# Reordering the edge-ranking pipeline in `rank_edges`: earlier row one-hots, a split query stage and a separate semaphore for the row buffers

A Trainium2 kernel in raw Bass, reviewed for correctness before it was run.

## The reference

~~~python
import numpy as np
import jax
import jax.numpy as jnp
def _softmax(x, axis=-1):
    return jax.nn.softmax(x, axis=axis)
def _gelu(x):
    return jax.nn.gelu(x, approximate=True)
def _silu(x):
    return jax.nn.silu(x)
def _sigmoid(x):
    return jax.nn.sigmoid(x)
def _layernorm(x, axis=-1, eps=1e-05):
    m = jnp.mean(x, axis=axis, keepdims=True)
    v = jnp.var(x, axis=axis, keepdims=True)
    return (x - m) / jnp.sqrt(v + eps)
def _scatter_add(tgt, idx, src, axis=0):
    return tgt.at[idx].add(src)
def _segment_sum(src, seg, n):
    return jax.ops.segment_sum(src, seg, n)
kernel_name = 'mk_gnn_resnorm_d4_gnn_r64_fb22fd'
def setup_inputs(seed: int=0):
    np.random.seed(seed)
    _w = jnp.asarray
    def _rec_inputs():
        import jax
        import jax.numpy as jnp
        _gk = jax.random.key(seed)
        x = -0.0005121 + 1.001 * jax.random.normal(jax.random.fold_in(_gk, 1), (100000, 64), jnp.float32)
        src = jax.random.randint(jax.random.fold_in(_gk, 2), (25000,), 0, 100000, jnp.int32)
        dst = jax.random.randint(jax.random.fold_in(_gk, 3), (25000,), 0, 100000, jnp.int32)
        _o = jnp.argsort(dst, stable=True)
        src = src[_o]
        dst = dst[_o]
        edge_weight = jax.random.uniform(jax.random.fold_in(_gk, 13), (25000,), jnp.float32, 0.0, 0.999999)
        return (x, src, dst, edge_weight)
    x, src, dst, edge_weight = _rec_inputs()
    def _L0_gnn_setup():
        import jax, jax.numpy as jnp
        import numpy as np
        N_NODES = 50000
        N_EDGES = 12500
        IN_CH = 64
        OUT_CH = 64
        NHEAD = 8
        def _edge_softmax(e, dst, num_nodes):
            mx = jax.ops.segment_max(e, dst, num_segments=num_nodes)
            mx = jax.lax.stop_gradient(mx)
            ex = jnp.exp(e - mx[dst])
            s = jax.ops.segment_sum(ex, dst, num_segments=num_nodes)
            return ex / s[dst]
        key = jax.random.key(seed)
        ks = jax.random.split(key, 10)
        ndata = jax.random.normal(ks[0], (N_NODES, IN_CH), dtype=jnp.float32)
        src = jax.random.randint(ks[1], (N_EDGES,), 0, N_NODES)
        dst = jax.random.randint(ks[2], (N_EDGES,), 0, N_NODES)
        sc = 1.0 / np.sqrt(IN_CH)
        W1 = jax.random.normal(ks[3], (IN_CH, OUT_CH), dtype=jnp.float32) * sc
        b1 = jnp.zeros((OUT_CH,), dtype=jnp.float32)
        W2 = jax.random.normal(ks[4], (IN_CH, OUT_CH), dtype=jnp.float32) * sc
        b2 = jnp.zeros((OUT_CH,), dtype=jnp.float32)
        Wres = jax.random.normal(ks[5], (IN_CH, OUT_CH), dtype=jnp.float32) * sc
        bres = jnp.zeros((OUT_CH,), dtype=jnp.float32)
        m = jnp.ones((3, NHEAD, OUT_CH // NHEAD), dtype=jnp.float32)
        return {'ndata': ndata, 'src': src, 'dst': dst, 'W1': W1, 'b1': b1, 'W2': W2, 'b2': b2, 'Wres': Wres, 'bres': bres, 'm': m}
    _L0_gnn_all = _L0_gnn_setup()
    _L0_gnn_in = {k: v for k, v in _L0_gnn_all.items() if k in ('W1', 'b1', 'W2', 'b2', 'Wres', 'bres', 'm')}
    del _L0_gnn_all
    def _L1_gnn_setup():
        import jax, jax.numpy as jnp
        import numpy as np
        N_NODES = 100000
        N_EDGES = 25000
        F_IN = 64
        F_OUT = 64
        K = 6
        key = jax.random.key(seed)
        k1, k2, k3, k4 = jax.random.split(key, 4)
        x = jax.random.normal(k1, (N_NODES, F_IN), dtype=jnp.float32)
        edge_index = jax.random.randint(k2, (2, N_EDGES), 0, N_NODES, dtype=jnp.int64)
        edge_weight = jax.random.uniform(k3, (N_EDGES,), dtype=jnp.float32)
        W = jax.random.normal(k4, (K, F_IN, F_OUT), dtype=jnp.float32) * (1.0 / np.sqrt(F_IN))
        b = jnp.zeros((F_OUT,), dtype=jnp.float32)
        return {'x': x, 'edge_index': edge_index, 'edge_weight': edge_weight, 'W': W, 'b': b}
    _L1_gnn_all = _L1_gnn_setup()
    _L1_gnn_in = {k: v for k, v in _L1_gnn_all.items() if k in ('W', 'b')}
    del _L1_gnn_all
    def _L2_gnn_setup():
        import jax, jax.numpy as jnp
        import numpy as np
        N_NODES = 100000
        N_EDGES = 18750
        D_FEAT = 64
        key = jax.random.key(seed)
        k1, k2, k3 = jax.random.split(key, 3)
        h = jax.random.normal(k1, (N_NODES, D_FEAT), dtype=jnp.float32)
        edge_src = jax.random.randint(k2, (N_EDGES,), 0, N_NODES, dtype=jnp.int32)
        edge_dst = jax.random.randint(k3, (N_EDGES,), 0, N_NODES, dtype=jnp.int32)
        return {'h': h, 'edge_src': edge_src, 'edge_dst': edge_dst}
    _L2_gnn_all = _L2_gnn_setup()
    _L2_gnn_in = {k: v for k, v in _L2_gnn_all.items() if k in ()}
    del _L2_gnn_all
    def _L3_gnn_setup():
        import jax, jax.numpy as jnp
        import numpy as np
        N_NODES = 50000
        N_EDGES = 12500
        D_IN = 64
        D_HID = 128
        D_OUT = 64
        key = jax.random.key(seed)
        k0, k1, k2, k3 = jax.random.split(key, 4)
        x = jax.random.normal(k0, (N_NODES, D_IN), dtype=jnp.float32)
        edge_index = jax.random.randint(k1, (2, N_EDGES), 0, N_NODES, dtype=jnp.int32)
        W1 = jax.random.normal(k2, (2 * D_IN, D_HID), dtype=jnp.float32) * 0.05
        b1 = jnp.zeros((D_HID,), dtype=jnp.float32)
        W2 = jax.random.normal(k3, (D_HID, D_OUT), dtype=jnp.float32) * 0.05
        b2 = jnp.zeros((D_OUT,), dtype=jnp.float32)
        return {'x': x, 'edge_index': edge_index, 'W1': W1, 'b1': b1, 'W2': W2, 'b2': b2}
    _L3_gnn_all = _L3_gnn_setup()
    _L3_gnn_in = {k: v for k, v in _L3_gnn_all.items() if k in ('W1', 'b1', 'W2', 'b2')}
    del _L3_gnn_all
    return {'x': x, 'src': src, 'dst': dst, 'edge_weight': edge_weight, 'L0_gnn_W1': _L0_gnn_in['W1'], 'L0_gnn_b1': _L0_gnn_in['b1'], 'L0_gnn_W2': _L0_gnn_in['W2'], 'L0_gnn_b2': _L0_gnn_in['b2'], 'L0_gnn_Wres': _L0_gnn_in['Wres'], 'L0_gnn_bres': _L0_gnn_in['bres'], 'L0_gnn_m': _L0_gnn_in['m'], 'L1_gnn_W': _L1_gnn_in['W'], 'L1_gnn_b': _L1_gnn_in['b'], 'L3_gnn_W1': _L3_gnn_in['W1'], 'L3_gnn_b1': _L3_gnn_in['b1'], 'L3_gnn_W2': _L3_gnn_in['W2'], 'L3_gnn_b2': _L3_gnn_in['b2']}
def reference(x, src, dst, edge_weight, L0_gnn_W1, L0_gnn_b1, L0_gnn_W2, L0_gnn_b2, L0_gnn_Wres, L0_gnn_bres, L0_gnn_m, L1_gnn_W, L1_gnn_b, L3_gnn_W1, L3_gnn_b1, L3_gnn_W2, L3_gnn_b2):
    import jax
    import jax.numpy as jnp
    def _L0_gnn_ref(ndata, src, dst, W1, b1, W2, b2, Wres, bres, m):
        import jax, jax.numpy as jnp
        import numpy as np
        N_NODES = 50000
        N_EDGES = 12500
        IN_CH = 64
        OUT_CH = 64
        NHEAD = 8
        def _edge_softmax(e, dst, num_nodes):
            mx = jax.ops.segment_max(e, dst, num_segments=num_nodes)
            mx = jax.lax.stop_gradient(mx)
            ex = jnp.exp(e - mx[dst])
            s = jax.ops.segment_sum(ex, dst, num_segments=num_nodes)
            return ex / s[dst]
        N = ndata.shape[0]
        H = NHEAD
        loop = jnp.arange(N, dtype=src.dtype)
        s = jnp.concatenate([src, loop])
        d = jnp.concatenate([dst, loop])
        mn = jnp.min(ndata, axis=-1, keepdims=True)
        mx = jnp.max(ndata, axis=-1, keepdims=True)
        x = (ndata - mn) / (mx - mn + 1e-05)
        l = (x @ W1 + b1).reshape(N, H, -1)
        r = (x @ W2 + b2).reshape(N, H, -1)
        le = jax.nn.sigmoid(l[s] + l[d])
        re = jax.nn.sigmoid(r[s] + r[d])
        le = _edge_softmax(le, d, N)
        re = _edge_softmax(re, d, N)
        ft_r = jax.ops.segment_sum(r[s] * le, d, num_segments=N)
        ft_l = jax.ops.segment_sum(ft_r[s] * re, d, num_segments=N)
        h = (m[0] * ft_l).reshape(N, -1) + (x @ Wres + bres)
        return h
    def _L1_gnn_ref(x, edge_index, edge_weight, W, b):
        import jax, jax.numpy as jnp
        import numpy as np
        N_NODES = 100000
        N_EDGES = 25000
        F_IN = 64
        F_OUT = 64
        K = 6
        n = x.shape[0]
        row, col = (edge_index[0], edge_index[1])
        deg = jax.ops.segment_sum(edge_weight, row, num_segments=n)
        dis = jnp.where(deg > 0, jax.lax.rsqrt(jnp.maximum(deg, 1e-30)), 0.0)
        norm = -dis[row] * edge_weight * dis[col]
        def prop(t):
            return jax.ops.segment_sum(norm[:, None] * t[col], row, num_segments=n)
        Kc = W.shape[0]
        Tx0 = x
        out = Tx0 @ W[0]
        Tx1 = prop(Tx0)
        out = out + Tx1 @ W[1]
        for k in range(2, Kc):
            Tx2 = 2.0 * prop(Tx1) - Tx0
            out = out + Tx2 @ W[k]
            Tx0, Tx1 = (Tx1, Tx2)
        return jax.nn.relu(out + b)
    def _L2_gnn_ref(h, edge_src, edge_dst):
        import jax, jax.numpy as jnp
        import numpy as np
        N_NODES = 100000
        N_EDGES = 18750
        D_FEAT = 64
        n = h.shape[0]
        ones = jnp.ones(edge_src.shape[0], dtype=h.dtype)
        deg_out = jnp.maximum(jax.ops.segment_sum(ones, edge_src, num_segments=n), 1.0)
        deg_in = jnp.maximum(jax.ops.segment_sum(ones, edge_dst, num_segments=n), 1.0)
        inv_sqrt_out = jax.lax.rsqrt(deg_out)
        inv_sqrt_in = jax.lax.rsqrt(deg_in)
        w = inv_sqrt_out[edge_src] * inv_sqrt_in[edge_dst]
        m = h[edge_src] * w[:, None]
        h_out = jax.ops.segment_sum(m, edge_dst, num_segments=n)
        return h_out
    def _L3_gnn_ref(x, edge_index, W1, b1, W2, b2):
        import jax, jax.numpy as jnp
        import numpy as np
        N_NODES = 50000
        N_EDGES = 12500
        D_IN = 64
        D_HID = 128
        D_OUT = 64
        row, col = (edge_index[0], edge_index[1])
        x_row = x[row]
        x_col = x[col]
        h = jnp.concatenate([x_row, x_col - x_row], axis=1)
        h = jax.nn.relu(h @ W1 + b1)
        h = h @ W2 + b2
        out = jax.ops.segment_max(h, row, num_segments=x.shape[0])
        out = jnp.where(jnp.isfinite(out), out, jnp.zeros_like(out))
        return out
    edge_index = jnp.stack([src, dst])
    x = _layernorm(x + _L0_gnn_ref(x, src, dst, L0_gnn_W1, L0_gnn_b1, L0_gnn_W2, L0_gnn_b2, L0_gnn_Wres, L0_gnn_bres, L0_gnn_m), axis=-1)
    x = _layernorm(x + _L1_gnn_ref(x, edge_index, edge_weight, L1_gnn_W, L1_gnn_b), axis=-1)
    x = _layernorm(x + _L2_gnn_ref(x, src, dst), axis=-1)
    x = _layernorm(x + _L3_gnn_ref(x, edge_index, L3_gnn_W1, L3_gnn_b1, L3_gnn_W2, L3_gnn_b2), axis=-1)
    return x
_drawn_inputs = setup_inputs
def setup_inputs(seed=0):
    import zlib
    import numpy as np
    out = dict(_drawn_inputs(seed))
    spreads = {'L0_gnn_b1': (0.0, 0.8),
     'L0_gnn_b2': (0.0, 0.1),
     'L0_gnn_bres': (0.0, 0.1),
     'L0_gnn_m': (1.0, 0.2),
     'L1_gnn_b': (0.0, 0.1),
     'L3_gnn_b1': (0.0, 0.393),
     'L3_gnn_b2': (0.0, 0.1)}
    factors = {'L0_gnn_W1': 8.0}
    for name, (base, spread) in spreads.items():
        noise = np.random.default_rng([zlib.crc32(name.encode()), seed]).standard_normal(out[name].shape)
        drawn = base * np.exp(spread * noise) if base else spread * noise
        out[name] = jnp.asarray(drawn.astype(out[name].dtype))
    for name, factor in factors.items():
        out[name] = (out[name] * factor).astype(out[name].dtype)
    return out
~~~

## The kernel before

This version passed the check below.

Parts that the change does not touch are left out, as marked.

~~~python
import concourse.bass as bass
from concourse import mybir
from contextlib import ExitStack
FP32 = mybir.dt.float32
I32 = mybir.dt.int32
U32 = mybir.dt.uint32
F16 = mybir.dt.float16
BF16 = mybir.dt.bfloat16
ALU = mybir.AluOpType
ACT = mybir.ActivationFunctionType
AX = mybir.AxisListType
P = 128
D = 64
N = 100000
E = 25000
NT = -(-E // P)
SLOTS = NT * P
CT = 7
NCH = NT // CT
NONE = N
LO = 784
BLK = 4
NBLK = NT // BLK
META = 8
# ... lines 25 to 48 left out
    first = 2 * ((lag + 3) // 2)
    def step(t):
        for d, fn in stages:
            if 0 <= t - d < count:
                fn(t - d, (t - d) // 2, (t - d) % 2)
    for t in range(first - 2):
        step(t)
    before = [ln.base + ln.k for ln in links]
    step(first - 2)
    step(first - 1)
    start = [ln.base + ln.k for ln in links]
    per = [z - a for a, z in zip(before, start)]
    with eng.Fori(first // 2, count // 2) as i:
        for ln, s, n in zip(links, start, per):
            ln.base, ln.k = i * n + (s - first // 2 * n), 0
        for bb in range(2):
            for d, fn in stages:
                b = (bb - d) % 2
                fn(i * 2 + (bb - d), i + (bb - d - b) // 2, b)
    for ln, s, n in zip(links, start, per):
        ln.base, ln.k = s + n * (count // 2 - first // 2), 0
    for t in range(count // 2 * 2, count + lag):
        step(t)
def wait(eng, sem, value):
    if isinstance(value, int) and value <= 0:
        return
    eng.wait_ge(sem, value)
def pass_gate(nc, pool, gate, gates, value):
    pool.wait_ge(gates, value)
    nc.gpsimd.tensor_tensor(gate[:, 0:1], gate[:, 1:2], gate[:, 1:2], ALU.add).then_inc(gates, 1)
class Scope(ExitStack):
    def __init__(self, nc, tag=""):
        super().__init__()
        self.nc, self.tag, self.sems = nc, tag, []
        self.callback(self.clear)
    def sb(self, name, shape, dt=FP32):
        return self.enter_context(self.nc.sbuf_tensor(self.tag + name, shape, dt))
    def ps(self, name, shape, dt=FP32):
        return self.enter_context(self.nc.psum_tensor(self.tag + name, shape, dt))
    def sem(self, name):
        self.sems.append(self.nc.alloc_semaphore(self.tag + name))
        return self.sems[-1]
    def clear(self):
        if self.sems:
            self.nc.clear_and_free_semaphores(self.sems)
            self.nc.all_engine_barrier()
    def block(self):
        return self.enter_context(self.nc.Block())
def constants(nc, c):
    with Scope(nc, "const_") as s:
        io = s.sb("iota_i", [P, LO], I32)
        pi = s.sb("part_i", [P, 1], I32)
        made = s.sem("made")
        piped = s.sem("linked")
        block = s.block()
        @block.gpsimd
        def _(pool):
            link = Link(pool, piped)
            link(pool.iota(io[:, :], pattern=[[1, LO]], base=0, channel_multiplier=0))
            link(pool.iota(pi[:, :], pattern=[[0, 1]], base=0, channel_multiplier=1))
            for t in (c.ident, c.ones, c.tri, c.rank_mask):
                link(pool.memset(t[:, :], 1.0))
            link(pool.affine_select(out=c.ident[:, :], in_=c.ident[:, :], compare_op=ALU.is_equal, fill=0.0,
                                    base=0, pattern=[[-1, P]], channel_multiplier=1))
            link(pool.affine_select(out=c.tri[:, :], in_=c.tri[:, :], compare_op=ALU.is_gt, fill=0.0,
                                    base=0, pattern=[[1, P]], channel_multiplier=-1))
            own = c.rank_mask[:, (BLK - 1) * P:BLK * P]
            link(pool.affine_select(out=own, in_=own, compare_op=ALU.is_gt, fill=0.0,
                                    base=0, pattern=[[-1, P]], channel_multiplier=1))
            pool.nop().then_inc(made, 1)
        @block.vector
        def _(dve):
            dve.wait_ge(made, 1)
            link = Link(dve, s.sem("dve_linked"))
            link(nc.vector.tensor_copy(c.iota16[:, :], io[:, :]))
            link(nc.vector.tensor_copy(c.iota_part[:, :], pi[:, :]))
            link(nc.vector.tensor_copy(c.ident16[:, :], c.ident[:, :]))
            link(nc.vector.memset(c.ones16[:, :], 1.0))
            link(nc.vector.memset(c.w128_16[:, :], 128.0))
def load_edges(nc, c, src, dst, ew):
    full = E // NT
    rest = E - full * NT
    with Scope(nc, "edges_") as s:
        arrived = s.sem("arrived")
        cleared = s.sem("cleared")
        linked = s.sem("linked")
        hi_i = s.sb("hi_i", [P, NT], I32)
        lo_i = s.sb("lo_i", [P, NT], I32)
        block = s.block()
        @block.sync
        def _(sp):
            sp.wait_ge(cleared, 3)
            for a, t in ((src, c.src), (dst, c.dst), (ew, c.ew)):
                sp.dma_start(t[0:full, :], a[0:full * NT].rearrange("(p t) -> p t", t=NT)).then_inc(arrived, 16)
                sp.dma_start(t[full:full + 1, 0:rest], a[full * NT:E].rearrange("(a t) -> a t", a=1)).then_inc(arrived, 16)
        @block.vector
        def _(dve):
            link = Link(dve, linked)
            nc.vector.memset(c.src[:, :], NONE).then_inc(cleared, 1)
            nc.vector.memset(c.dst[:, :], NONE).then_inc(cleared, 1)
            nc.vector.memset(c.ew[:, :], 0.0).then_inc(cleared, 1)
            dve.wait_ge(cleared, 3)
            dve.wait_ge(arrived, 96)
            for v, key, u, g in ((c.src, c.key_s, c.node_s, c.safe_s), (c.dst, c.key_d, c.node_d, c.safe_d)):
                link(nc.vector.tensor_single_scalar(hi_i[:, :], v[:, :], 127, ALU.bitwise_and))
                link(nc.vector.tensor_single_scalar(lo_i[:, :], v[:, :], 7, ALU.logical_shift_right))
                link(nc.vector.tensor_copy(key[:, :, 0], hi_i[:, :]))
                link(nc.vector.tensor_copy(key[:, :, 1], lo_i[:, :]))
                link(nc.vector.tensor_copy(key[:, :, 2], v[:, :]))
                link(nc.vector.scalar_tensor_tensor(out=u[:, :], in0=key[:, :, 0], scalar=float(LO), in1=key[:, :, 1],
                                                    op0=ALU.mult, op1=ALU.add))
                link(nc.vector.tensor_scalar(g[:, :], key[:, :, 2], float(N - 1), None, ALU.min))
def rank_edges(nc, c, key, rank, count, tag):
    H = 512
    with Scope(nc, tag) as s:
        kc = [s.sb(f"keys{b}", [P, BLK, 3]) for b in range(2)]
        oh_hi = [s.sb(f"onehot_hi{b}", [P, BLK, P], BF16) for b in range(2)]
        oh_lo = [s.sb(f"onehot_lo{b}", [P, BLK, LO], BF16) for b in range(2)]
        oh_hiT = [s.sb(f"onehot_hiT{b}", [P, BLK * P], BF16) for b in range(2)]
        diag_hi = s.sb("diag_hi", [P, BLK, P], F16)
        diag_lo = s.sb("diag_lo", [P, BLK, P], F16)
        tab_h = [s.sb(f"count_high{b}", [P, LO], BF16) for b in range(2)]
        tab_l = [s.sb(f"count_low{b}", [P, LO], BF16) for b in range(2)]
        near = [s.sb(f"near{b}", [P, BLK]) for b in range(2)]
        far = s.sb("far", [P, BLK])
        equal = s.sb("equal", [P, BLK * P])
        picked = s.sb("picked", [P, LO])
        run = s.ps("running", [P, 1024])
        got = [s.ps(f"got{k}", [P, 1024]) for k in range(2)]
        row_hi = s.ps("row_hi", [P, 512])
        row_v = s.ps("row_v", [P, 512])
        keys_in, diags, rows, hots, queried, extracted, counted, high, low, dve_l, cleared = (s.sem(n) for n in (
            "keys_in", "diags", "rows", "hots", "queried", "extracted", "counted", "high", "low", "dve_linked", "cleared"))
        block = s.block()
        @block.scalar
        def _(act):
            def diagonals(n, m, b):
                act.wait_ge(keys_in, n + 1)
                wait(act, rows, n)
                for k in range(BLK):
                    nc.scalar.activation(diag_hi[:, k, :], c.ident16[:, :], ACT.Copy, scale=kc[b][:, k, 0:1])
                    last = nc.scalar.activation(diag_lo[:, k, :], c.ident16[:, :], ACT.Copy, scale=kc[b][:, k, 1:2])
                last.then_inc(diags, 1)
            def high_part(n, m, b):
                act.wait_ge(counted, n + 1)
                wait(act, queried, n * BLK)
                nc.scalar.activation(tab_h[b][:, :], run[:, 0:LO], ACT.Copy).then_inc(high, 1)
            staged(act, NBLK, [(0, diagonals), (2, high_part)])
        @block.tensor
        def _(pe):
            pe.wait_ge(cleared, 1)
            for a, z in ((0, H), (H, LO)):
                nc.tensor.matmul(run[:, a:z], tab_h[1][:, 0:P], tab_h[1][:, a:z], start=True, stop=False,
                                 skip_group_check=True)
            def add_counts(n, m, b):
                pe.wait_ge(hots, n + 1)
                wait(pe, low, n)
                for k in range(BLK):
                    for a, z in ((0, H), (H, LO)):
                        last = nc.tensor.matmul(run[:, a:z], oh_hi[b][:, k, :], oh_lo[b][:, k, a:z], start=False, stop=False,
                                                skip_group_check=True)
                last.then_inc(counted, 1)
            def query(n, m, b):
                for k in range(BLK):
                    wait(pe, extracted, n * BLK + k - 1)
                    hot = oh_hiT[b][:, k * P:(k + 1) * P]
                    for a, z in ((0, H), (H, LO)):
                        nc.tensor.matmul(got[k % 2][:, a:z], hot, tab_h[1 - b][:, a:z], start=True, stop=False)
                        last = nc.tensor.matmul(got[k % 2][:, a:z], hot, tab_l[1 - b][:, a:z], start=False, stop=True)
                    last.then_inc(queried, 1)
            def spread(n, m, b):
                pe.wait_ge(diags, n + 1)
                wait(pe, hots, n)
                hi, lo = (d[:, :, :].rearrange("p a b -> p (a b)") for d in (diag_hi, diag_lo))
                nc.tensor.matmul(row_hi[:, :], c.ones16[:, :], hi, start=True, stop=True)
                nc.tensor.matmul(row_v[:, :], c.ones16[:, :], hi, start=True, stop=False)
                nc.tensor.matmul(row_v[:, :], c.w128_16[:, :], lo, start=False, stop=True).then_inc(rows, 1)
            staged(pe, NBLK, [(2, add_counts), (2, query), (0, spread)])
        @block.vector
        def _(dve):
            v = nc.vector
            link = Link(dve, dve_l)
            for b in range(2):
                link(v.memset(tab_l[b][:, :], 0.0))
                link(v.memset(tab_h[b][:, :], 0.0))
            v.memset(picked[:, :], 0.0).then_inc(cleared, 1)
            dve.wait_ge(cleared, 1)
            def take_keys(n, m, b):
                wait(dve, diags, n - 1)
                v.tensor_scalar(kc[b][:, :, :].rearrange("p a b -> p (a b)"),
                                key[:, :, :].rearrange("p a b -> p (a b)")[:, bass.ds(n * (3 * BLK), 3 * BLK)],
                                1.0, None, ALU.mult).then_inc(keys_in, 1)
                dve.wait_ge(keys_in, n + 1)
            def hot_hi(n, m, b):
                wait(dve, counted, n - 1)
                link.go(v.tensor_tensor(oh_hi[b][:, :, :], c.iota16[:, 0:P].unsqueeze(1).to_broadcast([P, BLK, P]),
                                        kc[b][:, :, 0:1].to_broadcast([P, BLK, P]), ALU.is_equal))
            def hot_lo(k):
                return lambda n, m, b: link.go(v.tensor_scalar(oh_lo[b][:, k, :], c.iota16[:, :], kc[b][:, k, 1:2], None,
                                                               ALU.is_equal))
            def hot_rows(n, m, b):
                dve.wait_ge(rows, n + 1)
                link.go(v.tensor_scalar(oh_hiT[b][:, :], row_hi[:, :], c.iota_part[:, :], None, ALU.is_equal))
                for k in range(BLK):
                    w = (k + 1) * P
                    link(v.scalar_tensor_tensor(out=equal[:, 0:w], in0=row_v[:, 0:w], scalar=kc[b][:, k, 2:3],
                                                in1=c.rank_mask[:, BLK * P - w:BLK * P], op0=ALU.is_equal,
                                                op1=ALU.mult, accum_out=near[b][:, k:k + 1]))
                v.tensor_copy(far[:, 0:1], near[b][:, 0:1]).then_inc(hots, 1)
            def extract(k):
                def fn(n, m, b):
                    dve.wait_ge(queried, n * BLK + k + 1)
                    v.tensor_tensor_reduce(out=picked[:, :], in0=got[k % 2][:, 0:LO], in1=oh_lo[b][:, k, :], scale=1.0,
                                           scalar=0.0, op0=ALU.mult, op1=ALU.add,
                                           accum_out=far[:, k:k + 1]).then_inc(extracted, 1)
                    dve.wait_ge(extracted, n * BLK + k + 1)
                return fn
            def low_part(n, m, b):
                link.go(v.tensor_tensor(rank[:, bass.ds(n * BLK, BLK)], near[b][:, :], far[:, :], ALU.add))
                dve.wait_ge(high, n + 1)
                v.tensor_tensor(tab_l[b][:, :], run[:, 0:LO], tab_h[b][:, :], ALU.subtract).then_inc(low, 1)
                dve.wait_ge(low, n + 1)
            staged(dve, NBLK, [(0, take_keys), (1, hot_hi), (1, hot_lo(0)), (2, extract(0)), (1, hot_lo(1)), (2, extract(1)),
                               (1, hot_lo(2)), (2, extract(2)), (1, hot_lo(3)), (2, extract(3)), (2, low_part), (1, hot_rows)],
                   [link])
            link(v.tensor_copy(count[:, :], run[:, 0:LO]))
def node_table(nc, c, table):
    with Scope(nc, "nodes_") as s:
        ones = s.sb("ones", [P, LO])
        incl = s.sb("inclusive", [P, LO])
        has = s.sb("has", [P, LO])
        out = s.sb("entries", [P, LO, 4])
        base = [s.ps(f"base{k}", [P, 1]) for k in range(2)]
        summed = s.sem("summed")
        based = s.sem("based")
        dve_l = s.sem("dve_linked")
        stored = s.sem("stored")
        filled = s.sem("filled")
        block = s.block()
        @block.tensor
        def _(pe):
            for k in range(2):
                pe.wait_ge(summed, k + 1)
                nc.tensor.matmul(base[k][:, :], c.tri[:, :], incl[:, LO - 1:LO], start=True, stop=True).then_inc(based, 1)
        @block.vector
        def _(dve):
            link = Link(dve, dve_l)
            link(nc.vector.memset(ones[:, :], 1.0))
            for k, cnt in enumerate((c.count_s, c.count_d)):
                nc.vector.tensor_tensor_scan(out=incl[:, :], data0=ones[:, :], data1=cnt[:, :], initial=0.0,
                                             op0=ALU.mult, op1=ALU.add).then_inc(summed, 1)
                dve.wait_ge(summed, k + 1)
                dve.wait_ge(based, k + 1)
                link(nc.vector.tensor_scalar(incl[:, :], incl[:, :], base[k][:, :], None, ALU.add))
                link(nc.vector.tensor_tensor(out[:, :, 2 * k], incl[:, :], cnt[:, :], ALU.subtract))
                link(nc.vector.tensor_scalar(has[:, :], cnt[:, :], 0.0, None, ALU.is_gt))
                link(nc.vector.tensor_tensor(out[:, :, 2 * k + 1], incl[:, :], has[:, :], ALU.mult))
            nc.vector.tensor_copy(has[:, 0:1], incl[:, 0:1]).then_inc(filled, 1)
        @block.sync
        def _(sp):
            sp.wait_ge(filled, 1)
            sp.dma_start(table.rearrange("(p a) k -> p a k", p=P), out[:, :, :]).then_inc(stored, 16)
            sp.wait_ge(stored, 16)
class SmallGather:
    def __init__(self, nc, s, job, turn=0, shared=None):
        self.nc, (self.table, self.index, self.rows, self.words) = nc, job
        if shared:
            self.slots, self.got, self.gate, self.staged, self.gathered, self.taken, self.gates = shared
        else:
            self.slots = [s.sb(f"small_stage{b}", [P, CT], I32) for b in range(2)]
            self.got = [s.sb(f"small_rows{b}", [P, CT * self.words]) for b in range(2)]
            self.gate = s.sb("small_gate", [P, 2], I32)
            self.staged, self.gathered, self.taken = (
                [s.sem(f"small_{n}{b}") for b in range(2)] for n in ("staged", "gathered", "taken"))
            self.gates = s.sem("small_gates")
        self.before = turn
    def shared(self):
        return self.slots, self.got, self.gate, self.staged, self.gathered, self.taken, self.gates
    def stage(self, n, m, b):
        wait(self.nc.sync, self.gathered[b], (m + self.before * PAIRS) * (16 * CT))
        self.nc.sync.dma_start(self.slots[b][:, :], self.index[:, bass.ds(n * CT, CT)]).then_inc(self.staged[b], 16)
    def take(self, n, m, b):
        w = CT * self.words
        self.nc.sync.wait_ge(self.gathered[b], (m + self.before * PAIRS + 1) * (16 * CT))
        self.nc.sync.dma_start(self.rows.rearrange("p t k -> p (t k)")[:, bass.ds(n * w, w)],
                               self.got[b][:, :]).then_inc(self.taken[b], 16)
    def end(self, sp):
        for b in range(2):
            sp.wait_ge(self.taken[b], (self.before + 1) * PAIRS * 16)
    def start(self, pool):
        self.nc.gpsimd.memset(self.gate[:, :], 0).then_inc(self.gates, 1)
    def gather(self, n, m, b):
        pool, w = self.nc.gpsimd, self.words
        pool.wait_ge(self.staged[b], (m + self.before * PAIRS + 1) * 16)
        wait(pool, self.taken[b], (m + self.before * PAIRS) * 16)
        pass_gate(self.nc, pool, self.gate, self.gates, n + self.before * NCH + 1)
        for k in range(CT):
            pool.indirect_dma_start(
                out=self.got[b][:, k * w:(k + 1) * w], out_offset=None, in_=self.table[:, :],
                in_offset=bass.IndirectOffsetOnAxis(ap=self.slots[b][:, k:k + 1].bitcast(U32), axis=0),
            ).then_inc(self.gathered[b], 16)
def gather_segments(nc, c, job_s, job_d, x, out, iso):
    with Scope(nc, "segs_") as s:
        first = SmallGather(nc, s, job_s)
        second = SmallGather(nc, s, job_d, turn=1, shared=first.shared())
        isolated = Isolated(nc, s, c, x, out, *iso)
        block = s.block()
        @block.sync
        def _(sp):
            for g in (first, second):
                staged(sp, NCH, [(0, g.stage), (1, g.take)])
            second.end(sp)
        @block.gpsimd
        def _(pool):
            first.start(pool)
            for g in (first, second):
                staged(pool, NCH, [(0, g.gather)])
        isolated.engines(block)
CW = CT * P
ZERO = SLOTS
PAIRS = NCH // 2
EPS = 1e-5
def bc(ap, n):
    return ap.unsqueeze(2).to_broadcast([ap.shape[0], ap.shape[1], n])
def slot_rows(nc, link, row, slot, tmp_i, tmp_p, tmp_t):
    link(nc.vector.tensor_copy(tmp_i[:, :], slot))
    link(nc.vector.tensor_single_scalar(tmp_p[:, :], tmp_i[:, :], 127, ALU.bitwise_and))
    link(nc.vector.tensor_single_scalar(tmp_t[:, :], tmp_i[:, :], 7, ALU.logical_shift_right))
    link(nc.vector.scalar_tensor_tensor(out=row, in0=tmp_p[:, :], scalar=float(NT), in1=tmp_t[:, :],
                                        op0=ALU.mult, op1=ALU.add))
def edge_records(nc, c):
    with Scope(nc, "rec_") as s:
        ti, tp, tt = (s.sb(n, [P, NT], I32) for n in ("ti", "tp", "tt"))
        pa, pb, ea_s, eb_s, ea_d, eb_d, ta, tb, own = (s.sb(n, [P, NT]) for n in
                                                      ("pa", "pb", "ea_s", "eb_s", "ea_d", "eb_d", "ta", "tb", "own"))
        linked = s.sem("linked")
        block = s.block()
        @block.vector
        def _(dve):
            link = Link(dve, linked)
            v = nc.vector
            def tt_(o, a, b, op):
                link(v.tensor_tensor(o, a, b, op))
            def ts_(o, a, x, op):
                link(v.tensor_scalar(o, a, x, None, op))
            for out, seg, col, rank in ((pa, c.seg_s, 0, c.rank_s), (pb, c.seg_d, 2, c.rank_d)):
                tt_(ta[:, :], seg[:, :, col], rank[:, :], ALU.add)
                slot_rows(nc, link, out[:, :], ta[:, :], ti, tp, tt)
            for out, seg, col in ((ea_s, c.seg_s, 1), (eb_s, c.seg_s, 3), (ea_d, c.seg_d, 1), (eb_d, c.seg_d, 3)):
                link(v.tensor_scalar(ta[:, :], seg[:, :, col], -1.0, 0.0, ALU.add, ALU.max))
# ... lines 399 to 432 left out
def sort_edges(nc, c, x, by_dst, by_src, out, iso):
    NB = 4
    W = 2 * D + META
# ... lines 436 to 568 left out
def source_scale(nc, c, same_row, w_row, deg_row, dis_table):
    T0, T1 = P, NT - P
    HALF = SLOTS // 2
# ... lines 572 to 631 left out
class Norm:
    def __init__(self, nc, s, c, n, rows=P, tag=""):
        self.nc, self.c, self.n = nc, c, n
        self.sum = s.sb(tag + "ln_sum", [rows, n])
        self.sq = s.sb(tag + "ln_sq", [rows, n, D])
        self.std = s.sb(tag + "ln_std", [rows, n])
        self.var_ready, self.rooted = s.sem(tag + "var_ready"), s.sem(tag + "rooted")
    def dve(self, dve, link, turn, y, out):
# ... lines 640 to 659 left out
def pieces():
    return ((0, 512), (512, CW))
def turn_64(nc, out, rows, ident, waits):
    if waits:
        return nc.tensor.matmul(out, rows, ident[:, :], start=True, stop=True)
    return nc.tensor.transpose(out, rows, ident[:, :])
class Gather:
    def __init__(self, nc, s, jobs, width):
# ... lines 668 to 778 left out
def attention_sums(nc, c, by_dst, same, stash, d_table, x1_table, small):
    H0 = 4
    with Scope(nc, "att_") as s:
        xb = [s.sb(f"ends{b}", [P, CT, 2 * D]) for b in range(2)]
        fl = [s.sb(f"same{b}", [P, CW]) for b in range(2)]
        xn = s.sb("normed", [P, CT, 2 * D])
        low, high_, rng = (s.sb(n, [P, 2 * CT]) for n in ("low", "high", "range"))
        xnT = s.sb("normedT", [P, CW])
        sg = s.sb("sigmoid", [P, CT, 4 * D])
# ... lines 788 to 838 left out
        def _(pe):
            def turn(n, m, b):
                pe.wait_ge(normed, n + 1)
                for h, (k0, k1) in enumerate(((0, H0), (H0, CT))):
                    wait(pe, evac, 2 * n + h)
                    for k in range(k0, k1):
                        mm = nc.tensor.transpose(pT[:, (k - k0) * P:(k - k0 + 1) * P], xn[:, k, :], c.ident[:, :])
                    mm.then_inc(turned, 1)
            def multiply(n, m, b):
# ... lines 848 to 869 left out
        def _(act):
            def evacuate(h, n):
                k0, k1 = ((0, H0), (H0, CT))[h]
                act.wait_ge(turned, 2 * n + h + 1)
                wait(act, product, n * CT)
                nc.scalar.activation(xnT[:, k0 * P:k1 * P], pT[:, 0:(k1 - k0) * P], ACT.Copy).then_inc(evac, 1)
            def square(n, m, b):
                act.wait_ge(centred, n + 1)
# ... lines 878 to 881 left out
            def read_product(n, m, b):
# ... lines 883 to 894 left out
                nc.scalar.activation(eb[b][:, :, 2 * D:4 * D], sg[:, :, 2 * D:4 * D], ACT.Exp).then_inc(expd, 1)
            staged(act, NCH, [(0, lambda n, m, b: evacuate(0, n)), (1, square), (0, lambda n, m, b: evacuate(1, n)),
                              (1, root), (0, read_product)])
        @block.vector
        def _(dve):
# ... lines 900 to 905 left out
            def scale(n, m, b):
                dve.wait_ge(loaded[b], m * 16 + 16)
                x2 = xb[b][:, :, :].rearrange("p t (e k) -> p (t e) k", e=2)
                n2 = xn[:, :, :].rearrange("p t (e k) -> p (t e) k", e=2)
                link.go(v.tensor_reduce(low[:, :], x2, AX.X, ALU.min))
                link(v.tensor_reduce(high_[:, :], x2, AX.X, ALU.max))
                link.go(v.scalar_tensor_tensor(out=rng[:, :], in0=high_[:, :], scalar=EPS, in1=low[:, :],
                                               op0=ALU.add, op1=ALU.subtract))
                wait(dve, turned, 2 * n)
                link(v.tensor_tensor(n2, x2, bc(low[:, :], D), ALU.subtract))
                link(v.reciprocal(rng[:, :], rng[:, :]))
                v.tensor_tensor(n2, n2, bc(rng[:, :], D), ALU.mult).then_inc(normed, 1)
# ... lines 918 to 966 left out
def attention_out(nc, c, same, stash, d_table, x1_table):
    with Scope(nc, "ato_") as s:
# ... lines 969 to 1020 left out
        def _(dve):
# ... lines 1022 to 1024 left out
            def body(n, m, b):
# ... lines 1026 to 1036 left out
                dve.wait_ge(back, n + 1)
                rows = pR[:, 0:CT * D].rearrange("p (t k) -> p t k", k=D)
                link(v.tensor_tensor(y[:, :, :], rows, so[:, :, 2 * D:3 * D], ALU.mult))
                link(v.tensor_tensor(y[:, :, :], y[:, :, :], so[:, :, 3 * D:4 * D], ALU.add))
                norm.dve(dve, link, n, y[:, :, :], o[b][:, :, :])
# ... lines 1042 to 1044 left out
def chebyshev_start(nc, c, x1_table, t0_src, x2_table):
    with Scope(nc, "ch0_") as s:
# ... lines 1047 to 1104 left out
        def _(dve):
# ... lines 1106 to 1108 left out
            def body(n, m, b):
                dve.wait_ge(product, n + 1)
                g.wait(dve, m, b)
                wait(dve, stored[b], m * 16)
                rows = pR[:, 0:CW].rearrange("p (t k) -> p t k", k=P)
                at = bass.ds(n * (CT * D), CT * D)
                link(v.tensor_scalar(flat(c.acc[:, :, :])[:, at].rearrange("p (t k) -> p t k", k=D), rows[:, :, 0:D], 1.0, None, ALU.mult))
                link(v.tensor_scalar(flat(c.t_even[:, :, :])[:, at].rearrange("p (t k) -> p t k", k=D), g.buf[b][:, :, D:2 * D], 1.0, None, ALU.mult))
                link(v.scalar_tensor_tensor(out=y[:, :, :], in0=rows[:, :, D:P], scalar=0.0, in1=g.buf[b][:, :, D:2 * D],
                                            op0=ALU.max, op1=ALU.add))
                norm.dve(dve, link, n, y[:, :, :], o[b][:, :, :])
# ... lines 1120 to 1122 left out
def chebyshev_hop(nc, c, k_hop, same, p_in, p_out):
    with Scope(nc, f"hop{k_hop}_") as s:
# ... lines 1125 to 1155 left out
        def _(pe):
            def turn(n, m, b):
# ... lines 1158 to 1161 left out
                mm.then_inc(turned, 1)
            def rows(n, m, b):
                pe.wait_ge(scanned, n + 1)
                wait(pe, finished, n)
                for k in range(CT):
                    mm = nc.tensor.matmul(pR[:, k * P:(k + 1) * P], sc[:, k * P:(k + 1) * P], c.wp[:, k_hop, :], start=True, stop=True)
                mm.then_inc(back, 1)
            staged(pe, NCH, [(0, turn), (1, rows)])
        if k_hop < 4:
            @block.scalar
# ... lines 1172 to 1297 left out
def light_layer(nc, c, same, x2_table, x3_table, out):
    with Scope(nc, "lgt_") as s:
# ... lines 1300 to 1349 left out
        def _(dve):
# ... lines 1351 to 1353 left out
            def body(n, m, b):
# ... lines 1355 to 1364 left out
                dve.wait_ge(back, n + 1)
                rows = pR[:, 0:CT * D].rearrange("p (t k) -> p t k", k=D)
                link(v.tensor_tensor(y[:, :, :], rows, bc(ri[:, :], D), ALU.mult))
                link(v.tensor_tensor(y[:, :, :], y[:, :, :], g.buf[b][:, :, D:2 * D], ALU.add))
                norm.dve(dve, link, 2 * n, y[:, :, :], o[b][:, :, :])
# ... lines 1370 to 1373 left out
            staged(dve, NCH, [(0, body)], [link])
def edge_layer(nc, c, far, x3_table, out):
    with Scope(nc, "edg_") as s:
        g = Gather(nc, s, [(x3_table, c.idx["a6"], 0, D), (x3_table, c.idx["a5"], D, D)], 2 * D)
        sca = Scatter(nc, s, out, c.out_a)
        fl = [s.sb(f"far{b}", [P, CW]) for b in range(2)]
        hin = s.sb("hin", [P, CT, 2 * D])
        hT = s.sb("hT", [P, CW])
# ... lines 1382 to 1395 left out
        def _(sp):
            def body(n, m, b):
                g.sp(sp, n, m, b)
                wait(sp, finished, n - 1)
                sp.dma_start(fl[b][:, :], flag_chunk(far, n)).then_inc(loaded[b], 16)
            staged(sp, NCH, [(0, body)])
        @block.gpsimd
# ... lines 1403 to 1435 left out
        def _(dve):
# ... lines 1437 to 1439 left out
            def body(n, m, b):
# ... lines 1441 to 1450 left out
                dve.wait_ge(back, n + 1)
                rows = pR[:, 0:CT * D].rearrange("p (t k) -> p t k", k=D)
                link(v.tensor_tensor(y[:, :, :], rows, c.b32[:, :].unsqueeze(1).to_broadcast([P, CT, D]), ALU.add))
                link(v.tensor_tensor(y[:, :, :], y[:, :, :], g.buf[b][:, :, 0:D], ALU.add))
                norm.dve(dve, link, n, y[:, :, :], sca.buf[b][:, :, :])
# ... lines 1456 to 1458 left out
class Isolated:
    R = 125
    CG = 16
    CHUNKS = N // (R * CG)
    def __init__(self, nc, s, c, x, out, first, count):
        R, CG = self.R, self.CG
# ... lines 1465 to 1469 left out
        self.sq = [s.sb(f"iso_squares{j}", [R, CG, D]) for j in range(2)]
        self.low, self.inv = s.sb("iso_low", [R, CG]), s.sb("iso_inv", [R, CG])
        self.mean = [s.sb(f"iso_mean{j}", [R, CG]) for j in range(2)]
        self.std = [s.sb(f"iso_std{j}", [R, CG]) for j in range(2)]
# ... lines 1474 to 1490 left out
    def tensor(self, pe):
# ... lines 1492 to 1507 left out
        staged(pe, self.count, [
            (0, lambda n, m, b: turn_and_multiply(0, self.xn, self.c.wiso, self.c.biso, n)),
            (1, lambda n, m, b: turn_and_multiply(1, self.x1, self.c.w1d, self.c.b1x, n))])
    def scalar(self, act):
        nc, R, CG = self.nc, self.R, self.CG
# ... lines 1513 to 1533 left out
        staged(act, self.count, [
            (1, lambda n, m, b: evacuate(0, n)),
            (2, lambda n, m, b: square(0, n)),
            (0, lambda n, m, b: load(n, b)),
            (3, lambda n, m, b: square(1, n)),
            (2, lambda n, m, b: root(0, n)),
            (3, lambda n, m, b: root(1, n)),
            (2, lambda n, m, b: evacuate(1, n)),
            (3, lambda n, m, b: store(n, b))])
        for b in range(2):
            act.wait_ge(self.stored[b], self.count // 2 * 16)
    def vector(self, dve):
# ... lines 1546 to 1549 left out
        def scale(n, m, b):
            x = self.xb[b][:, :, :]
            dve.wait_ge(self.loaded[b], m * 16 + 16)
            link.go(v.tensor_reduce(self.low[:, :], x, AX.X, ALU.min))
            link(v.tensor_reduce(self.inv[:, :], x, AX.X, ALU.max))
            link.go(v.scalar_tensor_tensor(out=self.inv[:, :], in0=self.inv[:, :], scalar=EPS, in1=self.low[:, :],
                                           op0=ALU.add, op1=ALU.subtract))
            wait(dve, self.turned[0], n)
            link(v.tensor_tensor(self.xn[:, :, :], x, bc(self.low[:, :], D), ALU.subtract))
            link(v.reciprocal(self.inv[:, :], self.inv[:, :]))
            v.tensor_tensor(self.xn[:, :, :], self.xn[:, :, :], bc(self.inv[:, :], D), ALU.mult).then_inc(self.fed[0], 1)
# ... lines 1561 to 1565 left out
        def first_sum(n, m, b):
            dve.wait_ge(self.product[0], n + 1)
            rows = self.pR[0][:, :].rearrange("p (t k) -> p t k", k=D)
            link(v.tensor_tensor(self.y[0][:, :, :], rows, self.xb[b][:, :, :], ALU.add))
            centre(0, n)
        def second_sum(n, m, b):
            dve.wait_ge(self.product[1], n + 1)
            rows = self.pR[1][:, :].rearrange("p (t k) -> p t k", k=D)
            link(v.scalar_tensor_tensor(out=self.y[1][:, :, :], in0=rows, scalar=0.0, in1=self.x1[:, :, :],
                                        op0=ALU.max, op1=ALU.add))
            centre(1, n)
# ... lines 1577 to 1592 left out
        staged(dve, self.count, [
            (0, scale),
            (1, first_sum),
            (2, second_sum),
            (1, lambda n, m, b: variance(0, n)),
            (2, lambda n, m, b: variance(1, n)),
            (1, lambda n, m, b: normalise(0, n, b)),
            (2, last_scale)], [link])
    def engines(self, block):
# ... lines 1602 to 1610 left out
def index_arrays(nc, c):
    with Scope(nc, "idx_") as s:
# ... lines 1613 to 1615 left out
        FAR = float(4 * N)
# ... lines 1617 to 1661 left out
FIRST_ISO = 18
class Bag:
    pass
def build(nc, a, out):
    def dram(name, shape):
        return nc.dram_tensor(name, shape, FP32).ap()
# ... lines 1668 to 1682 left out
    with Scope(nc) as s:
# ... lines 1684 to 1692 left out
        with Scope(nc) as r:
            c.ones, c.tri = r.sb("ones", [P, P]), r.sb("tri", [P, P])
            c.rank_mask = r.sb("rank_mask", [P, BLK * P])
            c.iota16, c.iota_part = r.sb("iota16", [P, LO], F16), r.sb("iota_part", [P, 1])
            c.ident16, c.ones16, c.w128_16 = r.sb("ident16", [P, P], F16), r.sb("ones16", [P, P], F16), r.sb("w128_16", [P, P], F16)
# ... lines 1698 to 1737 left out
_INS = ['x', 'src', 'dst', 'edge_weight', 'L0_gnn_W1', 'L0_gnn_b1', 'L0_gnn_W2', 'L0_gnn_b2', 'L0_gnn_Wres', 'L0_gnn_bres',
        'L0_gnn_m', 'L1_gnn_W', 'L1_gnn_b', 'L3_gnn_W1', 'L3_gnn_b1', 'L3_gnn_W2', 'L3_gnn_b2']
def kernel(**inputs):
# ... lines 1741 to 1746 left out
    for name in _INS:
        a = _np.ascontiguousarray(inputs[name])
        arrays[f"in_{name}_dram"] = a
        args[name] = nc.dram_tensor(f"in_{name}_dram", a.shape, _mybir.dt.from_np(a.dtype), kind="ExternalInput").ap()
    out = nc.dram_tensor("out_0_dram", (N, D), _mybir.dt.float32, kind="ExternalOutput").ap()
# ... lines 1752 to 1755 left out
~~~

## The change

The change shortens the critical loop between the tensor and vector engines in `rank_edges`. The row comparison `hot_rows` moves ahead of the extracts and gets its own semaphore, `rows_used`, so `spread` can refill `row_hi` and `row_v` sooner. On the tensor engine the first two table queries of a block are issued before its count matmuls, so the vector engine can extract while the counts accumulate. `hots` is now signalled by a small copy in `hots_made`, once all one-hots of the block have been issued.

~~~diff
--- before.py
+++ after.py
@@ -170,16 +170,17 @@
         tab_h = [s.sb(f"count_high{b}", [P, LO], BF16) for b in range(2)]
         tab_l = [s.sb(f"count_low{b}", [P, LO], BF16) for b in range(2)]
         near = [s.sb(f"near{b}", [P, BLK]) for b in range(2)]
         far = s.sb("far", [P, BLK])
+        read_mark = s.sb("read_mark", [P, 4])
         equal = s.sb("equal", [P, BLK * P])
         picked = s.sb("picked", [P, LO])
         run = s.ps("running", [P, 1024])
         got = [s.ps(f"got{k}", [P, 1024]) for k in range(2)]
         row_hi = s.ps("row_hi", [P, 512])
         row_v = s.ps("row_v", [P, 512])
-        keys_in, diags, rows, hots, queried, extracted, counted, high, low, dve_l, cleared = (s.sem(n) for n in (
-            "keys_in", "diags", "rows", "hots", "queried", "extracted", "counted", "high", "low", "dve_linked", "cleared"))
+        keys_in, diags, rows, rows_used, hots, queried, extracted, counted, high, low, dve_l, cleared = (s.sem(n) for n in (
+            "keys_in", "diags", "rows", "rows_used", "hots", "queried", "extracted", "counted", "high", "low", "dve_linked", "cleared"))
         block = s.block()
         @block.scalar
         def _(act):
             def diagonals(n, m, b):
@@ -200,31 +201,34 @@
             for a, z in ((0, H), (H, LO)):
                 nc.tensor.matmul(run[:, a:z], tab_h[1][:, 0:P], tab_h[1][:, a:z], start=True, stop=False,
                                  skip_group_check=True)
             def add_counts(n, m, b):
-                pe.wait_ge(hots, n + 1)
                 wait(pe, low, n)
                 for k in range(BLK):
                     for a, z in ((0, H), (H, LO)):
                         last = nc.tensor.matmul(run[:, a:z], oh_hi[b][:, k, :], oh_lo[b][:, k, a:z], start=False, stop=False,
                                                 skip_group_check=True)
                 last.then_inc(counted, 1)
-            def query(n, m, b):
-                for k in range(BLK):
+            def query(n, b, k0, k1):
+                for k in range(k0, k1):
                     wait(pe, extracted, n * BLK + k - 1)
                     hot = oh_hiT[b][:, k * P:(k + 1) * P]
                     for a, z in ((0, H), (H, LO)):
                         nc.tensor.matmul(got[k % 2][:, a:z], hot, tab_h[1 - b][:, a:z], start=True, stop=False)
                         last = nc.tensor.matmul(got[k % 2][:, a:z], hot, tab_l[1 - b][:, a:z], start=False, stop=True)
                     last.then_inc(queried, 1)
+            def first_queries(n, m, b):
+                pe.wait_ge(hots, n + 1)
+                wait(pe, low, n)
+                query(n, b, 0, 2)
             def spread(n, m, b):
                 pe.wait_ge(diags, n + 1)
-                wait(pe, hots, n)
+                wait(pe, rows_used, n)
                 hi, lo = (d[:, :, :].rearrange("p a b -> p (a b)") for d in (diag_hi, diag_lo))
                 nc.tensor.matmul(row_hi[:, :], c.ones16[:, :], hi, start=True, stop=True)
                 nc.tensor.matmul(row_v[:, :], c.ones16[:, :], hi, start=True, stop=False)
                 nc.tensor.matmul(row_v[:, :], c.w128_16[:, :], lo, start=False, stop=True).then_inc(rows, 1)
-            staged(pe, NBLK, [(2, add_counts), (2, query), (0, spread)])
+            staged(pe, NBLK, [(2, first_queries), (2, add_counts), (2, lambda n, m, b: query(n, b, 2, BLK)), (0, spread)])
         @block.vector
         def _(dve):
             v = nc.vector
             link = Link(dve, dve_l)
@@ -253,25 +257,28 @@
                     w = (k + 1) * P
                     link(v.scalar_tensor_tensor(out=equal[:, 0:w], in0=row_v[:, 0:w], scalar=kc[b][:, k, 2:3],
                                                 in1=c.rank_mask[:, BLK * P - w:BLK * P], op0=ALU.is_equal,
                                                 op1=ALU.mult, accum_out=near[b][:, k:k + 1]))
-                v.tensor_copy(far[:, 0:1], near[b][:, 0:1]).then_inc(hots, 1)
+                v.tensor_copy(read_mark[:, 0:1], near[b][:, 0:1]).then_inc(rows_used, 1)
             def extract(k):
                 def fn(n, m, b):
                     dve.wait_ge(queried, n * BLK + k + 1)
                     v.tensor_tensor_reduce(out=picked[:, :], in0=got[k % 2][:, 0:LO], in1=oh_lo[b][:, k, :], scale=1.0,
                                            scalar=0.0, op0=ALU.mult, op1=ALU.add,
                                            accum_out=far[:, k:k + 1]).then_inc(extracted, 1)
                     dve.wait_ge(extracted, n * BLK + k + 1)
                 return fn
+            def hots_made(n, m, b):
+                dve.wait_ge(rows_used, n + 1)
+                v.tensor_copy(read_mark[:, 2:3], near[b][:, 0:1]).then_inc(hots, 1)
             def low_part(n, m, b):
                 link.go(v.tensor_tensor(rank[:, bass.ds(n * BLK, BLK)], near[b][:, :], far[:, :], ALU.add))
                 dve.wait_ge(high, n + 1)
                 v.tensor_tensor(tab_l[b][:, :], run[:, 0:LO], tab_h[b][:, :], ALU.subtract).then_inc(low, 1)
                 dve.wait_ge(low, n + 1)
-            staged(dve, NBLK, [(0, take_keys), (1, hot_hi), (1, hot_lo(0)), (2, extract(0)), (1, hot_lo(1)), (2, extract(1)),
-                               (1, hot_lo(2)), (2, extract(2)), (1, hot_lo(3)), (2, extract(3)), (2, low_part), (1, hot_rows)],
-                   [link])
+            staged(dve, NBLK, [(0, take_keys), (1, hot_hi), (1, hot_lo(0)), (1, hot_rows), (2, extract(0)), (1, hot_lo(1)),
+                               (2, extract(1)), (1, hot_lo(2)), (2, extract(2)), (1, hot_lo(3)), (2, extract(3)),
+                               (1, hots_made), (2, low_part)], [link])
             link(v.tensor_copy(count[:, :], run[:, 0:LO]))
 def node_table(nc, c, table):
     with Scope(nc, "nodes_") as s:
         ones = s.sb("ones", [P, LO])
~~~

## The check

The check is the build for the chip, then a run in the instruction-level simulator with its race detector on. The run must end, and the outputs must be finite and agree with the reference within bounds. The ways it can end:

A. it passes
B. a data race: two accesses to the same memory (SBUF, PSUM or DRAM) that nothing orders, a PSUM bank conflict among them
C. a semaphore race: a wait that different increments can meet, or an increment or clear that is not ordered with a wait and can change what the wait sees
D. deadlock or hang: instructions wait on each other for ever, whether the build finds the cycle, the simulator stops, or the run times out
E. NaN or inf turns up in an output or on the way
F. wrong values: finite, but they differ from the reference by more than the check allows
G. a read of memory that was never written or still holds another tile's data, or an access out of bounds
H. the build refuses the kernel: no space, an operand or instruction that the hardware rules do not allow, or a check of the builder such as low-precision accumulation
I. the chip stops the program with an error

## The review, before the run

NT = 196 and NBLK = 49. The lag is 2, so `staged` unrolls t = 0..3, loops t = 4..47 and unrolls t = 48..50.

**Row banks.** `spread(n)` writes `row_hi` and `row_v` after `wait(pe, rows_used, n)`. The copy that raises `rows_used` follows four `link(...)` waits, so every read of both banks has finished. Safe.

**`oh_hiT[b]`.** `hot_rows(n)` now runs early in DVE step n+1. Its last PE readers are the four queries of n-2. `extract(3)` of n-2 waited for `queried` 4(n-2)+4 in step n. Safe.

**`oh_hi`, `oh_lo` towards PE.** `hot_lo(1..3)` now follow the link waits of `hot_rows`, so no link wait covers them before `hots`. The increment sits on a later DVE copy, and DVE is a strict FIFO. The passing version relies on the same rule in `diagonals`, where only the last of eight activations increments `diags`. Dropping the `hots` wait from `add_counts` is safe because `first_queries(n)` precedes it on PE. Rewriting is held by `wait(dve, counted, n - 1)` and the earlier extract waits.

**`oh_lo` back to DVE.** `extract(k)(n)` waits for `queried`, which PE raises only after `hots` n+1. The read-after-write is ordered.

**Tables.** `first_queries(n)` waits for `low` n, which implies `high` n, so both tables of n-1 are complete. `high_part(n)` still waits for `queried` 4n before overwriting `tab_h[b]`, and `low_part(n)` follows it. Each query still sees exactly the blocks before n, so the ranks keep their meaning.

**`got` banks.** Query k waits for `extracted` 4n+k-1. For k=0 that is the extract of k=2 in n-1; for k=2 it is `extract(0)` of n. The split keeps these counts. PSUM use stays 2+4+1+1 = 8 banks.

**`run`.** `add_counts(n)` still waits for `low` n, after both ACT and DVE have read it. Different banks separate it from `got`.

**Deadlock.** In step t DVE needs `rows` t (PE step t-1). It then needs two queries of t-2, which depend on `hots` t-1 and `low` t-2, both from DVE step t-1. Query 2 needs only `extract(0)`, already done. `high_part(t-2)` needs `add_counts(t-2)`, which needs no later DVE work. `spread(t)` needs `rows_used` t, raised before the extracts. No cycle.

**Counts.** `rows_used` and `hots` each rise once per block, to 49. Link increments stay 11 per full step, so the base computed from t = 2 and 3 holds. Each semaphore has one incrementing engine. DVE waits for the last `rows_used`, and PE for the last `hots`.

**Scratch.** `read_mark` columns 0 and 2 are never read. Column 0 is waited for in `hots_made`; column 2 is ordered through `queried`. Moving this write off `far` matters, because `hot_rows` now precedes the extracts. `near` is double-buffered, and `low_part`'s wait on `low` covers its earlier reader. The added space is 16 bytes per partition.

**Least trusted place.** `take_keys(n+2)` overwrites `kc[b]`, which `hot_lo(1..3)(n)` read as scalars through `link.go`. In steady state the wait after `extract(3)(n-1)` covers this. At startup no extract runs at t = 1: `hots_made(0)` waits only for `rows_used` 1, raised before those three instructions. `take_keys(2)` then waits only for `diags` 1. This write-after-read rests on DVE program order alone. An in-order engine takes the earlier operands first, so the values are right. A detector that demands a completion wait even here would report it. The visible old code shows no unwaited case that settles the point.

Chances: A 0.61, B 0.27, C 0.03, D 0.03, E 0.01, F 0.02, G 0.01, H 0.02, I 0.00.

Forecast: A

## The result

The version failed with a data race.

~~~text
RaceCondition: Single-core race (core 0)
WRITE(rank_s_keys0) without proper synchronization with prior op READ(rank_s_keys0) which is DVE instruction #76, but this WRITE is only synchronized with DVE instructions through #75.
Prior Instruction I-753 : DVE TensorScalarPtr out=[dt.bfloat16@rank_s_onehot_lo0_set+784:[[3136, 128], [1, 784]]] in=[dt.float16@iota16_set:[[784, 128], [1, 784]], dt.float32@rank_s_keys0_set+4:[[12, 128], [1, 1]]] op0=AluOpType.is_equal reverse0=False op1=AluOpType.bypass reverse1=False apply_transpose=False is_tensor_scalar_addr=False is_scalar_tensor_tensor=False is_tensor_tensor_scan=False negate_second_output=False  update:S[rank_s_dve_linked]++1
Current Instruction I-759 : DVE TensorScalarPtr wait:S[rank_s_diags]>=1 out=[dt.float32@rank_s_keys0_set:[[12, 128], [1, 12]]] in=[dt.float32@key_s_set+24:[[588, 128], [1, 12]], 1] op0=AluOpType.mult reverse0=False op1=AluOpType.bypass reverse1=False apply_transpose=False is_tensor_scalar_addr=False is_scalar_tensor_tensor=False is_tensor_tensor_scan=False negate_second_output=False  update:S[rank_s_keys_in]++1
~~~

## The repair

A later version passed the same check. Against the failing version:

~~~diff
--- before.py
+++ after.py
@@ -242,20 +242,21 @@
                 v.tensor_scalar(kc[b][:, :, :].rearrange("p a b -> p (a b)"),
                                 key[:, :, :].rearrange("p a b -> p (a b)")[:, bass.ds(n * (3 * BLK), 3 * BLK)],
                                 1.0, None, ALU.mult).then_inc(keys_in, 1)
                 dve.wait_ge(keys_in, n + 1)
             def hot_hi(n, m, b):
                 wait(dve, counted, n - 1)
                 link.go(v.tensor_tensor(oh_hi[b][:, :, :], c.iota16[:, 0:P].unsqueeze(1).to_broadcast([P, BLK, P]),
                                         kc[b][:, :, 0:1].to_broadcast([P, BLK, P]), ALU.is_equal))
             def hot_lo(k):
-                return lambda n, m, b: link.go(v.tensor_scalar(oh_lo[b][:, k, :], c.iota16[:, :], kc[b][:, k, 1:2], None,
-                                                               ALU.is_equal))
+                step = link.go if k < BLK - 1 else link
+                return lambda n, m, b: step(v.tensor_scalar(oh_lo[b][:, k, :], c.iota16[:, :], kc[b][:, k, 1:2], None,
+                                                            ALU.is_equal))
             def hot_rows(n, m, b):
                 dve.wait_ge(rows, n + 1)
                 link.go(v.tensor_scalar(oh_hiT[b][:, :], row_hi[:, :], c.iota_part[:, :], None, ALU.is_equal))
                 for k in range(BLK):
                     w = (k + 1) * P
                     link(v.scalar_tensor_tensor(out=equal[:, 0:w], in0=row_v[:, 0:w], scalar=kc[b][:, k, 2:3],
                                                 in1=c.rank_mask[:, BLK * P - w:BLK * P], op0=ALU.is_equal,
                                                 op1=ALU.mult, accum_out=near[b][:, k:k + 1]))
                 v.tensor_copy(read_mark[:, 0:1], near[b][:, 0:1]).then_inc(rows_used, 1)
~~~

## Why

**Which instructions.** In I-759 the input `key_s_set+24` is element n*(3*BLK) = 12n, so n = 2. Its wait `S[rank_s_diags]>=1` is `wait(dve, diags, n - 1)` with n = 2. The writer is therefore `take_keys(2)`, which overwrites `kc[0]` (`rank_s_keys0`).

In I-753 the output `onehot_lo0_set+784` is slot k = 1, since LO = 784. The scalar `keys0_set+4` is element 3k+1 of the key tile, so again k = 1. The reader is `hot_lo(1)` using buffer 0, and before `take_keys(2)` the only such block is n = 0.

**How the change opened the gap.** Take DVE step t = 1, where the stages with offset 2 do not run yet.
- In the old order this step was `take_keys(1)`, `hot_hi(0)`, `hot_lo(0..3)`, then `hot_rows(0)`. The four `link(...)` calls in `hot_rows` came after all the `hot_lo` instructions, and their waits covered them.
- In the new order `hot_rows` comes after `hot_lo(0)`. `hot_lo(1)`, `hot_lo(2)` and `hot_lo(3)` follow it, all through `link.go`, which increments without waiting.
- Next comes `hots_made(0)`. Its `dve.wait_ge(rows_used, n + 1)` waits for the copy at the end of `hot_rows(0)`, which stands directly before `hot_lo(1)`. That fits "only synchronized with DVE instructions through #75", with `hot_lo(1)` as #76.
- `hots_made` then raises `hots`, for which DVE does not wait here.
- Step t = 2 opens with `take_keys(2)`. It waits only for `diags` 1, which ACT raised from block 0's keys. That says nothing about `hot_lo(1)`.

So nothing DVE waited for implies that #76 has finished reading `kc[0]`, and the detector reports the write. `hot_lo(2)` and `hot_lo(3)` read the same tile with the same lack of cover; the message names only the first.

**Why only at the start.** From t = 2 on, `extract(3)` of the previous block stands after `hot_lo(3)` and ends with `dve.wait_ge(extracted, n * BLK + k + 1)`. That waits for a later DVE instruction and so covers the three reads. At t = 1 no extract runs. The new order relies on a stage that is absent in the prologue.

**The repair.** `step = link.go if k < BLK - 1 else link` makes `hot_lo(3)` wait as well as increment. All four `hot_lo` instructions count on the same `dve_linked` semaphore, so that wait covers k = 1, 2 and 3 before `take_keys(2)` can be issued. It is a real completion wait in front of the overwrite, so it supplies the missing order and does not hide the access from the detector. Increments per step do not change. The version with this single change passed.

**Not involved.** The split of `query`, the dropped `hots` wait in `add_counts`, `spread` waiting for `rows_used`, and `read_mark` all stayed as they were in the passing version.

**Not settled.** The class `Link` is left out, so "waits" and "does not wait" are read from its use and from the message. A DVE wait on `hots` at the end of `hots_made` would seem to close the same gap; not run. What the added wait costs per trip is not shown.

## On a chip

Probably only the checker objects, but nothing shown proves it. The Trainium skill's page "VectorE: DVE Perf Modes" measures stale data for an unwaited same-engine read after a write and says one intervening DVE operation removes it; it gives no measurement for a write after a read. Here the copy in `hots_made` stands between even `hot_lo(3)` and the overwrite on a strict FIFO engine, so the old keys have most likely been read by then.

## The review in hindsight

The review named the exact place and mechanism: "At startup no extract runs at t = 1", `hots_made(0)` waiting only for `rows_used` 1, and `take_keys(2)` waiting only for `diags` 1. It still chose A and gave B 0.27.

The review leaned on "An in-order engine takes the earlier operands first, so the values are right." Nothing shown refutes that, but it answers whether the result is correct. The check also runs a race detector, and the open question was whether program order on one engine counts as synchronization there. The review assumed that it probably does, and that was the step that went wrong.

It set the question aside with "The visible old code shows no unwaited case that settles the point." Yet that absence was itself a hint. In the old order every DVE reader of `kc[b]` was covered by the `link(...)` waits of `hot_rows`, and `extract` and `low_part` each end with DVE waiting for its own semaphore. Code that passed by waiting for itself at each such reuse, with no unwaited exception visible, gave no support for relying on order alone. The change had removed that cover in one trip, so the found gap deserved the larger share.

## What to carry to other kernels

When a stage that waits is moved earlier in a software pipeline, list the instructions that now follow it and ask which later wait covers their reads before the buffer is written again. Do this separately for the first trips, where stages of a larger offset do not run and their waits are missing. In this run the race detector did not accept program order on the vector engine as ordering a write after a read: its message asks for synchronization that reaches the reading instruction.
